# A change to a kernel

A Trainium2 kernel in Tile. Each change is traced through the code before it is run; then its result is given, and at the end why.

## The inputs

The reference program's inputs, by name, type and shape:

~~~text
x: float32 [6250, 256]
src: int32 [100000]
dst: int32 [100000]
edge_weight: float32 [100000]
L0_gnn_W: float32 [256, 256]
L0_gnn_b: float32 [256]
L0_mix_Wq: float32 [256, 256]
L0_mix_Wkv: float32 [512, 256]
L0_mix_Wproj: float32 [256, 256]
L0_mix_bproj: float32 [256]
L0_ffn_router_w: float32 [32, 256]
L0_ffn_router_b: float32 [32]
L0_ffn_W1: float32 [32, 256, 64]
L0_ffn_b1: float32 [32, 64]
L0_ffn_W2: float32 [32, 64, 256]
L0_ffn_b2: float32 [32, 256]
L1_gnn_W: float32 [256, 256]
L1_gnn_a_l: float32 [1, 4, 64]
L1_gnn_a_r: float32 [1, 4, 64]
L1_mix_kln_weight: float32 [8, 1, 32]
L1_mix_kln_bias: float32 [8, 1, 32]
L1_mix_vln_weight: float32 [8, 1, 32]
L1_mix_vln_bias: float32 [8, 1, 32]
L1_ffn_gate_w: float32 [256, 16]
L1_ffn_gate_b: float32 [16]
L1_ffn_w1: float32 [16, 256, 512]
L1_ffn_b1: float32 [16, 512]
L1_ffn_w2: float32 [16, 512, 256]
L1_ffn_b2: float32 [16, 256]
L1_ffn_gamma: float32 [256]
L1_ffn_beta: float32 [256]
~~~

## The kernel

This version passes the check below. Parts that the changes do not touch are left out, as marked.

~~~python
from contextlib import ExitStack
import concourse.bass as bass
import concourse.tile as tile
from concourse import mybir
from concourse.bass import ds
from concourse._compat import with_exitstack
F32 = mybir.dt.float32
I32 = mybir.dt.int32
U32 = mybir.dt.uint32
AF = mybir.ActivationFunctionType
OP = mybir.AluOpType
AX = mybir.AxisListType
PSUM = bass.MemoryType.PSUM
# ... lines 14 to 17 left out
P = 128
N = 6250
# ... lines 20 to 25 left out
GS = 256
NG = (E + NT * (GS - 1)) // GS
ES = NG * GS // P
# ... lines 29 to 34 left out
SC = 1024
LB = 13
GT = 32
B = P // 32
# ... lines 39 to 45 left out
def gps_kernel(ctx, tc, x, src, dst, edge_weight, g0_W, g0_b, m0_WqT, m0_WkvT, m0_WpT, m0_bp,
# ... lines 47 to 59 left out
    before = cst.tile([P, P], F32, name="before")
    nc.vector.tensor_scalar(before, iota, pcol, None, op0=OP.is_gt)
# ... lines 62 to 241 left out
        nc.vector.tensor_scalar(nt, nt, float(P), None, op0=OP.mult)
# ... lines 243 to 390 left out
        held = logits(0)
        for j, t0 in enumerate(range(0, NT, bt)):
# ... lines 393 to 566 left out
    with tc.tile_pool(name="l0", bufs=1) as lp:
# ... lines 568 to 576 left out
        with tc.tile_pool(name="w0", bufs=1) as wpl, tc.tile_pool(name="x0w", bufs=2) as xw, \
                tc.tile_pool(name="w0p", bufs=1, space=PSUM) as wps, \
                tc.tile_pool(name="x0p", bufs=2, space=PSUM) as xps:
# ... lines 580 to 648 left out
        with tc.tile_pool(name="g0w", bufs=4) as gw, tc.tile_pool(name="e0", bufs=1) as ep, \
                tc.tile_pool(name="e0t", bufs=3) as et, \
                tc.tile_pool(name="g0p", bufs=3, space=PSUM) as gps:
            def linear_attention():
                with tc.tile_pool(name="m0", bufs=1) as mp, tc.tile_pool(name="m0w", bufs=2) as mw:
# ... lines 654 to 664 left out
                    with tc.tile_pool(name="m0p", bufs=2, space=PSUM) as pps, \
                            tc.tile_pool(name="m0c", bufs=1, space=PSUM) as pcs:
                        cps = [pcs.tile([P, P + 1], F32, name=f"ctx{i}") for i in range(2)]
                        for t in range(NT):
# ... lines 669 to 671 left out
                            kv = pps.tile([P, 2 * C], F32, name="kv")
                            for c in range(2):
                                nc.tensor.matmul(kv, xT[:, c, :], wkv[:, c, :],
                                                 start=c == 0, stop=c == 1)
                            k = mw.tile([P, C], F32, name="k")
                            elu1(k, kv[:, :C], [P, C])
                            v1 = v1s[t % 3]
                            nc.scalar.copy(v1[:, :, :P], kv[:, C:].rearrange("p (h d) -> p h d", h=2))
# ... lines 680 to 688 left out
                    with tc.tile_pool(name="m0q", bufs=1, space=PSUM) as pps:
# ... lines 690 to 706 left out
                            at = mw.tile([P, 2, 4, 32], F32, name="at")
# ... lines 708 to 746 left out
    def general_sums():
        with tc.tile_pool(name="l0g", bufs=1) as lp:
# ... lines 749 to 766 left out
            with tc.tile_pool(name="u0", bufs=1) as up, tc.tile_pool(name="u0t", bufs=2) as ut, \
                    tc.tile_pool(name="u0p", bufs=1, space=PSUM) as ups:
                edge_sort(up, ut, ups)
            with tc.tile_pool(name="w0g", bufs=1) as wpl, \
                    tc.tile_pool(name="w0gp", bufs=1, space=PSUM) as wps:
                windows(wpl, wps, sw[1], 7, 0, [own0], [C], words0)
            with tc.tile_pool(name="g0gw", bufs=4) as gw, \
                    tc.tile_pool(name="g0gp", bufs=2, space=PSUM) as gps:
# ... lines 775 to 796 left out
    def experts(name, ne, nk, hid, w1_d, b1_d, w2_d, b2_d, rw_d, rb_d, ns, xs_d, ys_d, finish, beside=None):
# ... lines 798 to 800 left out
        with tc.tile_pool(name=name, bufs=1) as fp, tc.tile_pool(name=name + "w", bufs=2) as fw:
# ... lines 802 to 813 left out
            with tc.tile_pool(name=name + "p", bufs=2, space=PSUM) as pps, \
                    tc.tile_pool(name=name + "a", bufs=1) as fb:
# ... lines 816 to 823 left out
            with tc.tile_pool(name=name + "q", bufs=2, space=PSUM) as pps, \
                    tc.tile_pool(name=name + "b", bufs=1) as fb, \
                    tc.tile_pool(name=name + "v", bufs=3) as fv:
# ... lines 827 to 878 left out
    def lists1(pool, pps):
# ... lines 880 to 902 left out
        pen = pool.tile([P, SC], F32, name="pen")
        far = pen
# ... lines 905 to 911 left out
        nc.vector.tensor_tensor(pen, w, v, op=OP.is_equal)
        nc.vector.tensor_scalar(pen, pen, 1.0, -LOW, op0=OP.subtract, op1=OP.mult)
        sp = pool.tile([P, 2, SC // 32], F32, name="sp")
        nc.vector.tensor_copy(sp[:, 0], pen[:, ::32])
        nc.vector.tensor_reduce(sp[:, 1], pen.rearrange("p (j s) -> p j s", s=32)[:, :, 1:],
# ... lines 917 to 919 left out
        for d, val, s in ((pen_d, pen, SC), (q_d, sp[:, 0], SC // 32), (sp_d, sp[:, 1], SC // 32)):
# ... lines 921 to 943 left out
    def layer1_rows(ys_d):
        with tc.tile_pool(name="r1", bufs=1) as mp, tc.tile_pool(name="r1w", bufs=2) as mw, \
                tc.tile_pool(name="r1p", bufs=2, space=PSUM) as pps, \
                tc.tile_pool(name="r1l", bufs=1, space=PSUM) as lps:
# ... lines 948 to 960 left out
            with tc.tile_pool(name="li1", bufs=1) as lp:
# ... lines 962 to 965 left out
            def normed(t0):
                n = min(4, NT - t0)
                yg = mw.tile([P, 4, C], F32, name="yg")
                results(yg, ys_d, 0, t0, n)
                nc.vector.scalar_tensor_tensor(xs[:, t0:t0 + n, :], yg[:, :n, :], 0.0,
                                               xs[:, t0:t0 + n, :], op0=OP.max, op1=OP.add)
                nc.sync.dma_start(xs1_d[:, t0:t0 + n, :], xs[:, t0:t0 + n, :])
                xn = mw.tile([P, 4, C], F32, name="xn")
                layernorm(mw, xs[:, t0:t0 + n, :], xn, n)
                nc.scalar.dma_start(xr_d[:, t0:t0 + n, :], xn[:, :n, :])
                xTs = []
                for t in range(n):
                    xTs.append(turned(xn[:, t, :], "xT", 8))
                    nc.sync.dma_start(xnT_d[t0 + t], xTs[-1])
                return xTs
            def turned(a, name, bufs):
                p = pps.tile([P, 2, P], F32, name="tr", bufs=3)
                for c in range(2):
                    nc.tensor.transpose(p[:, c, :], a[:, c * P:(c + 1) * P], ident)
                o = mw.tile([P, 2, P], F32, name=name, bufs=bufs)
                nc.scalar.copy(o, p)
                return o
            ahead = normed(0)
            for t0 in range(0, NT, 4):
                xTs, ahead = ahead, normed(t0 + 4) if t0 + 4 < NT else None
                for t, xT in enumerate(xTs, t0):
                    r = rows(t)
                    hp = pps.tile([P, C], F32, name="hp")
                    for c in range(2):
                        nc.tensor.matmul(hp, xT[:, c, :], w1[:, c, :], start=c == 0, stop=c == 1)
                    h = mw.tile([P, C + 8], F32, name="h", bufs=4)
                    nc.vector.tensor_scalar(h[:, :C], hp, 0.0, None, op0=OP.min)
                    nc.vector.scalar_tensor_tensor(h[:, :C], hp, 0.0, h[:, :C],
                                                   op0=OP.max, op1=OP.add)
                    hT = turned(h, "hT", 2)
                    lr = pps.tile([P, 8], F32, name="lr")
                    for c in range(2):
                        nc.tensor.matmul(lr, hT[:, c, :], alr[:, c, :], start=c == 0, stop=c == 1)
                    nc.scalar.copy(h[:, C:], lr)
                    nc.sync.dma_start(h_d[t * P:t * P + r, :], h[:r, :CR])
                    nc.sync.dma_start(hl_d[t * P:(t + 1) * P, :], h[:, CR:])
    def order1():
        with tc.tile_pool(name="e1", bufs=1) as ep, tc.tile_pool(name="e1t", bufs=3) as et, \
                tc.tile_pool(name="e1p", bufs=1, space=PSUM) as eps_:
            for _ in edge_order(ep, et, eps_, srt1, 1):
                pass
    experts("f0", 32, 1, 64, f0_W1, f0_b1, f0_W2, f0_b2, f0_rwT, f0_rb,
            *slots_f0, layer1_rows, order1)
    xpool.close()
    with tc.tile_pool(name="g1", bufs=1) as gp, tc.tile_pool(name="g1b", bufs=2) as gw:
        idx1 = gp.tile([P, 8 * QB], I32, name="idx1")
        lo1 = gp.tile([P, 8 * QB], F32, name="lo1")
        hl = gp.tile([P, NT + 1, 4], F32, name="hl")
        nc.sync.dma_start(idx1, idx_d)
        nc.sync.dma_start(lo1, lo_d)
        nc.sync.dma_start(hl, hl_d.rearrange("(t p) k -> p t k", p=P))
        hlf = hl.rearrange("p t k -> p (t k)")
        zc = gp.tile([P, 1], F32, name="zc")
        nc.vector.memset(zc, 0.0)
        nc.scalar.copy(acc, zc.to_broadcast([P, (NT + 1) * CR]))
        with tc.tile_pool(name="g1bp", bufs=1, space=PSUM) as pps:
            exi = pps.tile([P, 2 * 4 * GT + P], F32, name="exi")
            exs = [exi[:, i * 4 * GT:(i + 1) * 4 * GT].rearrange("p (t k) -> p t k", k=4)
                   for i in range(2)]
            iop = exi[:, 8 * GT:]
            nc.vector.tensor_copy(iop, iota)
            def keys_values():
                with tc.tile_pool(name="m1", bufs=1) as mp, tc.tile_pool(name="m1w", bufs=2) as mw:
                    kw, kb = (mp.tile([P, 2], F32, name=n) for n in ("kw", "kb"))
                    vw, vb = (mp.tile([P, 2, P], F32, name=n) for n in ("vw", "vb"))
                    with nc.allow_non_contiguous_dma(reason="a word of each feature"):
                        for t, d in ((kw, m1_kw), (kb, m1_kb)):
                            nc.sync.dma_start(t, d.rearrange("(h p) -> p h", p=P))
                    for t, d in ((vw, m1_vw), (vb, m1_vb)):
                        nc.sync.dma_start(t.rearrange("p h c -> p (h c)"), bass.AP(
                            tensor=d.tensor, offset=d.offset, ap=[[0, P], [1, C]]))
                    same = mp.tile([P, P], F32, name="same")
                    nc.vector.memset(same, 0.0)
                    for j in range(4):
                        nc.vector.memset(same[32 * j:32 * j + 32, 32 * j:32 * j + 32], 1.0)
                    us = [mp.tile([P, 2, 2, P + 1], F32, name=f"u{i}") for i in range(3)]
# ... lines 1047 to 1053 stand in the diff
                            nc.sync.dma_start(xr[:, :n, :], xr_d[:, t0:t0 + n, :])
                            yield
                            heads = lambda a: a[:, :n, :].rearrange("p t (j d) -> p (t j) d", d=32)
                            over = lambda a: a[:, :8 * n, None].to_broadcast([P, 8 * n, 32])
                            sm = mw.tile([P, 16], F32, name="sm")
                            nc.vector.tensor_reduce(sm[:, :8 * n], heads(xr), AX.X, OP.add)
                            nc.vector.scalar_tensor_tensor(heads(xr), over(sm), -1.0 / 32, heads(xr),
                                                           op0=OP.mult, op1=OP.add)
                            sq = mw.tile([P, 2, C], F32, name="sq")
                            nc.scalar.activation(sq[:, :n, :], xr[:, :n, :], AF.Square)
                            yield
                            sd = mw.tile([P, 16], F32, name="sd")
                            nc.vector.tensor_reduce(sd[:, :8 * n], heads(sq), AX.X, OP.add)
                            nc.scalar.activation(sd[:, :8 * n], sd[:, :8 * n], AF.Sqrt,
                                                 scale=1.0 / 31)
                            yield
                            nc.vector.tensor_scalar(sd[:, :8 * n], sd[:, :8 * n], LN_EPS, None,
                                                    op0=OP.add)
                            nc.vector.reciprocal(sd[:, :8 * n], sd[:, :8 * n])
                            u = us[t0 // 2 % 3]
                            for t in range(n):
                                nc.vector.tensor_tensor(
                                    u[:, t, :, :P].rearrange("p h (j d) -> p h j d", d=32),
                                    xr[:, t].rearrange("p (h j d) -> p h j d", h=2, d=32),
                                    sd[:, 8 * t:8 * t + 8].rearrange("p (h j) -> p h j", h=2)
                                    [:, :, :, None].to_broadcast([P, 2, 4, 32]), op=OP.mult)
# ... lines 1080 to 1097 stand in the diff
                            nc.vector.tensor_tensor(rv, srow, vw[:, h, :], op=OP.mult)
                            nc.vector.scalar_tensor_tensor(rv, vb[:, h, :], float(N), rv,
                                                           op0=OP.mult, op1=OP.add)
                            nc.vector.scalar_tensor_tensor(kv, rv, kb[:, h:h + 1], kv,
                                                           op0=OP.mult, op1=OP.add)
                            nc.vector.scalar_tensor_tensor(kv, kv, 1.0 / N, same,
                                                           op0=OP.mult, op1=OP.mult)
                            nc.vector.tensor_add(kvm[:, h, :], kv, ident)
                            yield
            hws = [gp.tile([P, 8, 32], F32, name=f"hw{i}") for i in range(2)]
            for hw in hws:
                nc.vector.memset(hw, 0.0)
            def rows_to(t0, n):
                hg = []
                for u in range(0, n, 8):
                    h8 = gw.tile([P, 8, CR], F32, name="h8", bufs=8)
                    for i in range(min(8, n - u)):
                        t = t0 + u + i
                        gather(h8[:, i, :], h_d, idx1[:, t:t + 1])
                    hg.append(h8)
                return hg
            def own_logits(t0, n):
                pen = gw.tile([P, 33], F32, name="pen", bufs=3)
                fr = gw.tile([4, 2, GT * B], F32, name="fr", bufs=3)
                if n < GT:
                    nc.vector.memset(pen, LOW)
                for b in range(B):
                    nc.sync.dma_start(pen[32 * b:32 * b + n, :], bass.AP(
                        tensor=pen_d.tensor, offset=pen_d.offset + t0 * P + 32 * b,
                        ap=[[P, n], [1, 33]]))
                nc.sync.dma_start(fr[:, :, :n * B], bass.AP(
                    tensor=fr_d.tensor, offset=fr_d.offset + t0 * B,
                    ap=[[0, 4], [TS * B, 2], [1, n * B]]))
                brk = gw.tile([P, 2, 4, 32], F32, name="brk", bufs=3)
                for d in range(2):
                    nc.vector.tensor_copy(brk[:, d], pen[:, None, d:d + 32].to_broadcast([P, 4, 32]))
                    nc.vector.memset(brk[:, d, :, 31 * d:31 * d + 1], LOW)
                ofs = group_values(own1[1], t0 // 8, DVE, (NT - 1) * 4, (n + 7) // 8)
                hw = hws[t0 // GT % 2]
                p4 = pps.tile([32, 4 * P], F32, name="p4", bufs=1)
                nj = (n + 3) // 4
                for u in range(0, n, 8):
                    m = min(8, n - u)
                    q = (t0 + u) // 8
                    on = bass.AP(tensor=hw.tensor, offset=hw.offset + 33 * (u // 4),
                                 ap=[hw.ap[0], [33, 2], [8, 4]])
                    for k in range(2):
                        own = hlf[:, 4 * k:][:, ds(ofs[u // 8], 4)][:, None, :].to_broadcast([P, 2, 4])
                        if k == 0:
                            nc.vector.tensor_scalar(on, own, in1[0][:, q:q + 1], None, op0=OP.mult)
                        else:
                            nc.vector.scalar_tensor_tensor(on, own, in1[1][:, q:q + 1], on,
                                                           op0=OP.mult, op1=OP.add)
                    ST = gw.tile([P, 8 * P], F32, name="ST", bufs=4)
                    nc.sync.dma_start(ST[:, :m * P], bass.AP(
                        tensor=lob_d.tensor, offset=lob_d.offset + (t0 + u) * P,
                        ap=[[0, P], [1, m * P]]))
                    nc.vector.tensor_scalar(ST[:, :m * P], ST[:, :m * P], pcol, None,
                                            op0=OP.is_equal)
                    for j in range(0, m, 4):
                        w = min(4, m - j) * P
# ... lines 1159 to 1169 stand in the diff
                for b in range(B):
                    nc.sync.dma_start(alz[32 * b:32 * b + n], bass.AP(
                        tensor=al_d.tensor, offset=al_d.offset + 4 * t0 * P + 32 * b,
                        ap=[[P, n], [GT * P, 4], [1, 32]]))
                return alz
            def weigh(t0, n, hg, alz, pen, fr, brk, before_):
                z = gw.tile([P, 4, GT], F32, name="z")
                if n < GT:
                    nc.vector.memset(z, LOW)
                for u in range(0, n, 8):
                    m = min(8, n - u)
                    nc.vector.tensor_copy(z[:, :, u:u + m].rearrange("p k t -> p t k"),
                                          hg[u // 8][:, :m, C:])
                zs, zl, zt = (gw.tile([P, 4, 32], F32, name=q) for q in ("zs", "zl", "zt"))
                flat = lambda a: a.rearrange("p k s -> p (k s)")
                nc.vector.transpose(flat(zs), flat(z))
                nc.vector.tensor_add(zs, zs, alz)
                for o in (zt, zl):
                    nc.vector.scalar_tensor_tensor(o, zs, 0.2, zs, op0=OP.mult, op1=OP.max)
                def scans():
                    f = gw.tile([P, 2, 4, 32], F32, name="fv")
                    nc.vector.tensor_tensor_scan(flat(f[:, 0]), flat(brk[:, 0]), flat(zt), LOW,
                                                 op0=OP.add, op1=OP.max)
                    nc.vector.tensor_tensor_scan(flat(f[:, 1])[:, ::-1], flat(brk[:, 1])[:, ::-1],
                                                 flat(zt)[:, ::-1], LOW, op0=OP.add, op1=OP.max)
                    return f
                f = scans()
                nc.vector.tensor_copy(ends[:, 0, :4], f[:, 0, :, 31])
                nc.vector.tensor_copy(ends[:, 1, :4], f[:, 1, :, 0])
                et = gw.tile([P, 2, 32], F32, name="et")
                nc.vector.transpose(et.rearrange("p a t -> p (a t)"),
                                    ends.rearrange("p a t -> p (a t)"))
                ab = gw.tile([4, 2, GT, B], F32, name="ab")
                for b in range(B):
                    nc.vector.tensor_copy(ab[:, :, :, b], et[32 * b:32 * b + 4])
                nr = n * B
                xy = gw.tile([4, 260], F32, name="xy")
                if before_ is None:
                    nc.vector.memset(xy[:, 0:1], LOW)
                else:
                    nc.vector.tensor_copy(xy[:, 0:1], before_)
                if n < GT:
                    nc.vector.memset(xy[:, 1:], LOW)
                else:
                    nc.vector.memset(xy[:, 129 + nr:130 + nr], LOW)
                row_ = lambda a: ab[:, a].rearrange("p t b -> p (t b)")[:, :nr]
                nc.vector.tensor_tensor_scan(xy[:, 1:1 + nr], fr[:, 0, :nr], row_(0), xy[:, 0:1],
                                             op0=OP.add, op1=OP.max)
                nc.vector.tensor_tensor_scan(xy[:, 129:129 + nr][:, ::-1], fr[:, 1, :nr][:, ::-1],
                                             row_(1)[:, ::-1], LOW, op0=OP.add, op1=OP.max)
                sc = gw.tile([4, 1], F32, name="sc")
                nc.vector.tensor_tensor(sc, xy[:, 0:1], xy[:, 129:130], op=OP.max)
                nc.vector.tensor_tensor(sc, xy[:, 0:1], sc, op=OP.subtract)
                for b in range(B):
                    o = turn[32 * b:32 * b + 4]
                    nc.vector.tensor_copy(o[:, 0:2, :], bass.AP(
                        tensor=xy.tensor, offset=xy.offset + b, ap=[xy.ap[0], [130, 2], [B, 32]]))
                    nc.vector.tensor_copy(o[:, 2, :], sc.to_broadcast([4, 32]))
                tr = gw.tile([P, 3, 32], F32, name="trn")
                nc.vector.transpose(tr.rearrange("p a t -> p (a t)"),
                                    turn.rearrange("p a t -> p (a t)"))
                for a, i in ((0, 0), (1, 31)):
                    nc.vector.scalar_tensor_tensor(zt[:, :, i], tr[:, a, :4], pen[:, 32 * a:32 * a + 1],
                                                   zt[:, :, i], op0=OP.add, op1=OP.max)
                f = scans()
                nc.vector.tensor_tensor(f[:, 0], f[:, 0], f[:, 1], op=OP.max)
                nc.vector.tensor_tensor(zl, zl, f[:, 0], op=OP.subtract)
                nc.vector.transpose(flat(z), flat(zl))
                for u in range(0, n, 8):
                    m = min(8, n - u)
                    nc.scalar.activation(exs[t0 // GT % 2][:, u:u + m, :],
                                         z[:, :, u:u + m].rearrange("p k t -> p t k"), AF.Exp)
                fc = None
                if before_ is not None:
                    fc = gw.tile([P, 4], F32, name="fc")
                    nc.scalar.activation(fc, tr[:, 2, :4], AF.Exp)
                    nc.vector.tensor_scalar(fc, fc, 1.0, in1[2][:, t0 // 8:t0 // 8 + 1],
                                            op0=OP.subtract, op1=OP.mult)
                    nc.vector.tensor_scalar(fc, fc, 1.0, None, op0=OP.add)
                return xy[:, nr:nr + 1], fc
            def scaled(t0, fc):
                off = group_values(own1[0], t0 // 8, DVE, (NT - 1) * CR, 1)
                a = acc[:, ds(off[0], CR)]
                nc.vector.tensor_tensor(
                    a[:, :C].rearrange("p (k d) -> p k d", k=4),
                    a[:, :C].rearrange("p (k d) -> p k d", k=4),
                    fc[:, :, None].to_broadcast([P, 4, 64]), op=OP.mult)
                nc.vector.tensor_tensor(a[:, C:], a[:, C:], fc, op=OP.mult)
            def added(t0, pss):
                off = group_values(own1[0], t0 // 8, DVE, (NT - 1) * CR, len(pss))
                for g, ps in enumerate(pss):
                    q = t0 // 8 + g
                    for a, k in ((acc, in1[0]), (acc[:, CR:], in1[1])):
                        a = a[:, ds(off[g], CR)]
                        nc.vector.scalar_tensor_tensor(a, ps, k[:, q:q + 1], a,
                                                       op0=OP.mult, op1=OP.add)
                    yield
            def gain(t0, n, hg, fc, due):
                ex = exs[t0 // GT % 2]
                pss = []
                for u in range(0, n, 8):
                    m = min(8, n - u)
                    h8 = hg[u // 8]
                    v = h8[:, :m, :C].rearrange("p i (k d) -> p i k d", k=4)
                    nc.vector.tensor_tensor(
                        v, v, ex[:, u:u + m, :, None].to_broadcast([P, m, 4, 64]), op=OP.mult)
                    nc.scalar.copy(h8[:, :m, C:], ex[:, u:u + m, :])
                    next(due, None)
                    S = gw.tile([P, 8, P], F32, name="S", bufs=4)
                    nc.vector.tensor_tensor(
                        S[:, :m, :], iop[:, None, :].to_broadcast([P, m, P]),
                        lo1[:, t0 + u:t0 + u + m, None].to_broadcast([P, m, P]), op=OP.is_equal)
                    ps = pps.tile([P, CR], F32, name="ps", bufs=4)
                    for i in range(m):
                        nc.tensor.matmul(ps, S[:, i, :], h8[:, i, :], start=i == 0, stop=i == m - 1)
                    pss.append(ps)
                    beside.step()
                for _ in due:
                    pass
                if fc is not None:
                    scaled(t0, fc)
                return added(t0, pss)
            class Steps:
                def __init__(self, gen, rate):
                    self.gen, self.rate, self.due = gen, rate, 0.0
                def step(self):
                    self.due += self.rate
                    while self.due >= 1.0:
                        next(self.gen, None)
                        self.due -= 1.0
                def rest(self):
                    for _ in self.gen:
                        pass
            beside = Steps(keys_values(), 1.1)
            ends = gw.tile([P, 2, 32], F32, name="ends", bufs=1)
            nc.vector.memset(ends, 0.0)
            turn = gw.tile([P, 3, 32], F32, name="turn", bufs=1)
# ... lines 1307 to 1318 stand in the diff
                for _ in due:
                    pass
                beside.rest()
    def general_attention():
        pen_d = tc.dram_tile([(ES + 1) * P], F32, name="pen_g")
        q_d = tc.dram_tile([ES * B + 1], F32, name="q_g")
        sp_d = tc.dram_tile([ES * B], F32, name="sp_g")
        fr_d = tc.dram_tile([2, ES * B], F32, name="fr_g")
        with ExitStack() as ctx_edge:
            gp = ctx_edge.enter_context(tc.tile_pool(name="gg", bufs=1))
            own1 = [gp.tile([1, NG], I32, name=f"own1_{i}") for i in range(2)]
            hl = gp.tile([P, NT, 4], F32, name="hl")
            lo1 = gp.tile([P, ES], F32, name="lo1")
            idx1 = gp.tile([P, ES], I32, name="idx1")
            nc.sync.dma_start(hl, hl_d[:NT * P, :].rearrange("(t p) k -> p t k", p=P))
            def words1(pool, wi, nt, put, g, n):
                view = srtx[:(NW + 1) * GS].rearrange("(w s) -> w s", s=GS)
                raw = pool.tile([P, GS + 1], I32, name="raw", bufs=2)
                wn = pool.tile([P, 1], I32, name="wn", bufs=2)
                nc.vector.tensor_scalar(wn, wi, 1.0, None, op0=OP.add)
                gather(raw[:, 1:], view, wn)
                wb = pool.tile([P, 1], I32, name="wb", bufs=2)
                nc.vector.tensor_scalar(wb, wi, 1.0, None, op0=OP.max)
                prev = pool.tile([P, GS], I32, name="prev", bufs=2)
                gather(prev, view, wb)
                nc.vector.tensor_copy(raw[:, 0:1], prev[:, GS - 1:])
                it = pool.tile([P, GS], I32, name="it", bufs=2)
                nc.vector.tensor_scalar(it, raw[:, 1:], (1 << LB) - 1, None, op0=OP.bitwise_and)
                is_ = pool.tile([P, GS + 1], I32, name="is", bufs=2)
                nc.vector.tensor_scalar(is_, raw, LB, None, op0=OP.arith_shift_right)
                val = [pool.tile([P, GS], F32, name=f"val{k}") for k in range(2)]
                nc.vector.tensor_copy(val[0], it)
                nc.vector.tensor_scalar(val[1], is_[:, 1:], nt, float(TAG >> LB), op0=OP.subtract,
                                        op1=OP.subtract)
                put(val[0], idx1)
                put(val[1], lo1)
                pen = pool.tile([P, GS], F32, name="pen", bufs=2)
                nc.vector.tensor_tensor(pen, is_[:, 1:], is_[:, :GS], op=OP.is_equal)
                nc.vector.tensor_scalar(pen, pen, 1.0, -LOW, op0=OP.subtract, op1=OP.mult)
                sp = pool.tile([P, 2, 2 * B], F32, name="sp", bufs=2)
                nc.vector.tensor_copy(sp[:, 0, :], pen[:, ::32])
                nc.vector.tensor_reduce(sp[:, 1, :], pen.rearrange("p (j s) -> p j s", s=32)[:, :, 1:],
                                        AX.X, OP.min)
                g0 = g * P
                nc.sync.dma_start(pen_d[g0 * GS:(g0 + n) * GS].rearrange("(g s) -> g s", s=GS), pen[:n, :])
                for k, d in enumerate((q_d, sp_d)):
                    nc.sync.dma_start(d[2 * B * g0:2 * B * (g0 + n)].rearrange("(g j) -> g j", j=2 * B),
                                      sp[:n, k, :])
            with tc.tile_pool(name="w1", bufs=1) as wpl, \
                    tc.tile_pool(name="w1p", bufs=1, space=PSUM) as wps:
                windows(wpl, wps, srt1, LB + 7, TAG >> (LB + 7), own1, [4, CR], words1)
                last = wpl.tile([1, P], F32, name="last")
                nc.vector.memset(last, LOW)
                nc.sync.dma_start(pen_d[ES * P:].rearrange("(o s) -> o s", o=1), last)
                nc.sync.dma_start(q_d[ES * B:].rearrange("(o s) -> o s", o=1), last[:, 0:1])
                qs = wpl.tile([2 * B, 3, NG], F32, name="qs")
                for k, d in enumerate((q_d[:ES * B], q_d[1:], sp_d)):
                    nc.sync.dma_start(qs[:, k, :], d.rearrange("(p c) -> p c", p=2 * B))
                for k in range(2):
                    nc.vector.tensor_add(qs[:, k, :], qs[:, k, :], qs[:, 2, :])
                    nc.sync.dma_start(fr_d[k:k + 1, :].rearrange("o (p c) -> p (o c)", p=2 * B),
                                      qs[:, k, :])
            nc.vector.memset(acc, 0.0)
            hlf = hl.rearrange("p t k -> p (t k)")
            with tc.tile_pool(name="g1b", bufs=2) as gw, \
                    tc.tile_pool(name="g1bp", bufs=2, space=PSUM) as pps:
                def onehot(t0, m):
                    S = gw.tile([P, 4, P], F32, name="S", bufs=3)
                    nc.vector.tensor_tensor(
                        S[:, :m, :], iota[:, None, :].to_broadcast([P, m, P]),
                        lo1[:, t0:t0 + m, None].to_broadcast([P, m, P]), op=OP.is_equal)
                    return S
                def fetch(t0, n):
                    hg = []
                    for u in range(0, n, 8):
                        h8 = gw.tile([P, 8, CR], F32, name="hg", bufs=8)
                        for i in range(min(8, n - u)):
                            t = t0 + u + i
                            gather(h8[:, i, :], h_d, idx1[:, t:t + 1])
                        hg.append(h8)
                    pen = gw.tile([P, 33], F32, name="pen")
                    fr = gw.tile([4, 2, GT * B], F32, name="fr")
                    cq = gw.tile([P, 2], F32, name="cq")
                    if n < GT:
                        nc.vector.memset(pen, LOW)
                    for b in range(B):
                        nc.sync.dma_start(pen[32 * b:32 * b + n, :], bass.AP(
                            tensor=pen_d.tensor, offset=pen_d.offset + t0 * P + 32 * b,
                            ap=[[P, n], [1, 33]]))
                    nc.sync.dma_start(fr[:, :, :n * B], bass.AP(
# ... lines 1409 to 1412 left out
                    brk = gw.tile([P, 2, 4, 32], F32, name="brk")
                    for d in range(2):
                        nc.vector.tensor_copy(brk[:, d], pen[:, None, d:d + 32].to_broadcast([P, 4, 32]))
                        nc.vector.memset(brk[:, d, :, 31 * d:31 * d + 1], LOW)
# ... lines 1417 to 1435 left out
                    return hg, pe, pen, fr, cq, brk
                def weigh(t0, n, hg, pe, pen, fr, cq, brk, before_):
# ... lines 1438 to 1450 left out
                    def scans():
                        f = gw.tile([P, 2, 4, 32], F32, name="fv")
                        nc.vector.tensor_tensor_scan(flat(f[:, 0]), flat(brk[:, 0]), flat(zt), LOW,
                                                     op0=OP.add, op1=OP.max)
                        nc.vector.tensor_tensor_scan(flat(f[:, 1])[:, ::-1], flat(brk[:, 1])[:, ::-1],
# ... lines 1456 to 1477 left out
                    nc.vector.tensor_tensor_scan(xy[:, 1:1 + nr], fr[:, 0, :nr], row_(0), xy[:, 0:1],
                                                 op0=OP.add, op1=OP.max)
                    nc.vector.tensor_tensor_scan(xy[:, 129:129 + nr][:, ::-1], fr[:, 1, :nr][:, ::-1],
# ... lines 1481 to 1492 left out
                    for a, i in ((0, 0), (1, 31)):
                        nc.vector.scalar_tensor_tensor(zt[:, :, i], tr[:, a, :4], pen[:, 32 * a:32 * a + 1],
# ... lines 1495 to 1504 left out
                    if before_ is not None:
                        fc = gw.tile([P, 4], F32, name="fc")
                        nc.scalar.activation(fc, tr[:, 2, :4], AF.Exp)
                        nc.vector.tensor_scalar(fc, fc, 1.0, cq[:, 1:2], op0=OP.subtract, op1=OP.mult)
                        nc.vector.tensor_scalar(fc, fc, 1.0, None, op0=OP.add)
                        off = group_values(own1[1], t0 // 2, DVE, (NT - 1) * CR, 1)
                        a = acc[:, ds(off[0], CR)]
                        nc.vector.tensor_tensor(
                            a[:, :C].rearrange("p (k d) -> p k d", k=4),
                            a[:, :C].rearrange("p (k d) -> p k d", k=4),
                            fc[:, :, None].to_broadcast([P, 4, 64]), op=OP.mult)
                        nc.vector.tensor_tensor(a[:, C:], a[:, C:], fc, op=OP.mult)
# ... lines 1517 to 1539 left out
                chunks = [(t, min(GT, ES - t)) for t in range(0, ES, GT)]
                held, most = fetch(*chunks[0]), None
                for i, (t0, n) in enumerate(chunks):
                    ahead = fetch(*chunks[i + 1]) if i + 1 < len(chunks) else None
                    most = weigh(t0, n, *held, most)
# ... lines 1545 to 1553 left out
    for t0 in range(0, NT, CH):
        nc.sync.dma_start(xs[:, t0:t0 + CH, :], xs1_d[:, t0:t0 + CH, :])
    def expert_pairs(ne, nk, hid, w1_d, b1_d, w2_d, b2_d, rw_d, rb_d, ns, xs_d, ys_d):
# ... lines 1557 to 1559 left out
        with ExitStack() as ctx1:
# ... lines 1561 to 1566 left out
            with tc.tile_pool(name="f1w", bufs=1) as wp_:
# ... lines 1568 to 1572 left out
                with tc.tile_pool(name="f1a", bufs=2) as fw, tc.tile_pool(name="f1b", bufs=1) as fb, \
                        tc.tile_pool(name="f1p", bufs=2, space=PSUM) as pps:
# ... lines 1575 to 1610 left out
                with tc.tile_pool(name="f1x", bufs=1) as fb, tc.tile_pool(name="f1v", bufs=2) as fv, \
                        tc.tile_pool(name="f1q", bufs=2, space=PSUM) as pps:
# ... lines 1613 to 1667 left out
            with tc.tile_pool(name="f1f", bufs=2) as fw:
# ... lines 1669 to 1691 left out
def _program(inputs):
# ... lines 1693 to 1696 left out
    for name in _INS:
# ... lines 1698 to 1704 left out
        args.append(nc.dram_tensor(f"in_{name}", a.shape, mybir.dt.from_np(a.dtype),
                                   kind="ExternalInput").ap())
    args.append(nc.dram_tensor("out_0", (N, C), F32, kind="ExternalOutput").ap())
# ... lines 1708 to 1715 left out
~~~

## The check

Each version is built for the chip and then run in the instruction-level simulator with its race detector on. The run must end, and the outputs must be finite and agree with the reference within bounds. A version can fail by a data race, a semaphore race, a deadlock, NaN or inf, wrong values, a read of memory that it has not written, or a refusal by the build. The simulator fills memory that was never written with NaN and refuses most reads of bytes that still belong to an earlier tile. Tile gives a tile its slot at its first write; tiles of one tag take their slots in the order in which the code first writes them, while other ready work may be reordered; a deadlock over slots is found when the kernel is built.

## Change 1, to the kernel above

~~~diff
--- before.py
+++ after.py
@@ -1047,7 +1047,7 @@
                     for u in us:
                         nc.vector.memset(u[:, :, :, P:], 1.0)
                     with tc.tile_pool(name="m1c", bufs=1, space=PSUM) as pcs:
-                        kvp = [pcs.tile([P, P + 1], F32, name=f"kv{i}") for i in range(2)]
+                        kvp = [pcs.tile([P, 2 * P + 1], F32, name=f"kv{i}") for i in range(2)]
                         for t0 in range(0, NT, 2):
                             n = min(2, NT - t0)
                             xr = mw.tile([P, 2, C], F32, name="xr", bufs=3)
@@ -1080,18 +1080,18 @@
                             for t in range(n):
                                 r = rows(t0 + t)
                                 for h in range(2):
-                                    nc.tensor.matmul(kvp[h], u[:r, t, h, :P], u[:r, t, h, :],
+                                    nc.tensor.matmul(kvp[h][:, :P + 1], u[:r, t, h, :P], u[:r, t, h, :],
                                                      start=t0 + t == 0, stop=t0 + t == NT - 1)
                             yield
                         for h in range(2):
                             kv = mw.tile([P, P], F32, name="kvs")
                             su = mw.tile([P, 1], F32, name="su")
-                            nc.vector.tensor_copy(su, kvp[h][:, P:])
+                            nc.vector.tensor_copy(su, kvp[h][:, P:P + 1])
                             nc.vector.tensor_tensor(kv, kvp[h][:, :P], vw[:, h, :], op=OP.mult)
                             nc.vector.scalar_tensor_tensor(kv, vb[:, h, :], su, kv,
                                                            op0=OP.mult, op1=OP.add)
                             nc.vector.tensor_scalar(kv, kv, kw[:, h:h + 1], None, op0=OP.mult)
-                            srow = pps.tile([P, P], F32, name="p4", bufs=1)
+                            srow = kvp[h][:, P + 1:]
                             nc.tensor.matmul(srow, su.to_broadcast([P, P]), ident,
                                              start=True, stop=True)
                             rv = mw.tile([P, P], F32, name="rv")
@@ -1159,11 +1159,11 @@
                         i = (u + j) // 4
                         nc.tensor.matmul(p4[:, :w], hw[:, i, :], ST[:, j * P:j * P + w],
                                          start=i == 0, stop=i == nj - 1)
+                return p4, pen, fr, brk
+            def own_part(t0, n, p4):
                 a4 = gw.tile([32, 4 * P], F32, name="a4")
                 nc.scalar.copy(a4, p4)
                 nc.scalar.dma_start(al_d[t0 // GT].rearrange("k (j s) -> (k j) s", s=4 * P), a4)
-                return pen, fr, brk
-            def own_part(t0, n):
                 alz = gw.tile([P, 4, 32], F32, name="alz")
                 if n < GT:
                     nc.vector.memset(alz, 0.0)
@@ -1307,12 +1307,14 @@
             nc.vector.memset(turn, 0.0)
             chunks = [(t, min(GT, TS - t)) for t in range(0, TS, GT)]
             with tc.manual_schedule():
-                hgs, lgs, most, due = [], [], None, iter(())
+                hgs, lgs, als, most, due = [], [], [], None, iter(())
                 for i in range(len(chunks) + 2):
                     if i >= 2:
                         t0, n = chunks[i - 2]
-                        most, fc = weigh(t0, n, hgs[i - 2], own_part(t0, n), *lgs[i - 2], most)
+                        most, fc = weigh(t0, n, hgs[i - 2], als[i - 2], *lgs[i - 2][1:], most)
                         due = gain(t0, n, hgs[i - 2], fc, due)
+                    if 1 <= i <= len(chunks):
+                        als.append(own_part(*chunks[i - 1], lgs[i - 1][0]))
                     if i < len(chunks):
                         hgs.append(rows_to(*chunks[i]))
                         lgs.append(own_logits(*chunks[i]))
~~~

### Trace

1. Hunks, in order.
 (a) `kvp` tiles widen from 129 to 257 fp32 columns, in PSUM pool `m1c`, bufs=1, names kv0 and kv1.
 (b) The accumulating matmul now writes `kvp[h][:, :P + 1]`; `su` reads `kvp[h][:, P:P + 1]`; `srow` becomes `kvp[h][:, P + 1:]` instead of a `pps` tile of tag p4.
 (c) `own_logits` returns `p4, pen, fr, brk` right after its matmuls. The copy to `a4` and the DMA into `al_d` move to `own_part(t0, n, p4)`.
 (d) The driver adds the list `als`. `own_part` for chunk i-1 runs in trip i, after weigh/gain of i-2 and before `rows_to`/`own_logits` of i. `weigh` takes `als[i - 2]` and `*lgs[i - 2][1:]`.

2. PSUM space. `exi` is 2*4*32+128 = 384 fp32 = 1536 bytes, one bank. p4 is 4*128*4 = 2048 bytes, one bank with bufs=1. `ps` with bufs=4 holds four banks (CR is not printed, but a [P, CR] matmul output must fit one bank). kv0 and kv1 are 257*4 = 1028 bytes each, under 2048, so one bank each. The total is 1+1+4+2 = 8 banks. Since PSUM tiles are padded to a bank, the total has not moved.

3. Shapes in hunk (b). The moving operand `u[:r, t, h, :]` has 129 columns and the output `[:, :129]` has 129. `[:, 128:129]` is one column, matching `su` [P, 1]. `[:, 129:]` of 257 is 128 columns; `ident` gives 128 and `rv` and `vw[:, h, :]` are 128 wide. Output M is 128 from `su.to_broadcast([P, P])`. The start is byte 516, a multiple of 4, and the end is 1028, so a single bank. `rv` has one PSUM input, which is legal for VectorE.

4. Does the `srow` matmul's `start=True` destroy the accumulated sums? The Trainium skill, on PSUM, says the flag clears the written bits over the whole 2 KiB bank in the quadrants written, not the data. The sums of `kvp[h]` received their last matmul at `start=t0 + t == 0, stop=t0 + t == NT - 1` with t0=48, t=0, before the `for h` loop. No later matmul adds to columns 0..128. For h=0 only kv0's bank is cleared; kv1 is another bank and its group is finished too. Columns 129..256 are first written by this matmul and fully covered on 128 partitions. Nothing reads columns 0..128 after it: `su` and `kv` read them above it in program order, and `rv` reads `srow` only. The values hold.

5. Can the `srow` matmul run beside a DVE read in the same bank? It needs `su`, which the first DVE copy produces, but the next DVE line `nc.vector.tensor_tensor(kv, kvp[h][:, :P], vw[:, h, :], op=OP.mult)` still reads the bank, at disjoint columns. The byte ranges do not overlap, so a tracker by address would leave a bank collision here. The dependency tracking of the tile layer goes by bank for two engines within one tensor, and both accesses are in tensor kv{h}. The matmul therefore waits for that read. The `rv` read waits for the matmul as a true dependency. This closes on the bank-level rule; it is the one new pairing that byte tracking alone would not order.

6. Lifetime of p4, bufs=1. Trip 0: `own_logits(chunk 0)` writes p4. Trip 1: `own_part(chunk 0)` copies it with `nc.scalar.copy(a4, p4)`, then `own_logits(chunk 1)` writes the next p4. Trip 2: weigh(0), gain(0), `own_part(1)`, `own_logits(2)`. In every trip the last reader of the old tile is written before the first writer of the new one. In trip len(chunks) `own_part` consumes the last p4 and no new one follows.

7. Does anything ask for a p4 slot while one is held across the trips? In gain, `beside.step()` advances `keys_values`. Its former request was `srow = pps.tile(... name="p4", bufs=1)`, which with p4 of chunk i-1 held until after gain(i-2) would have waited for a later-written copy. That request is gone. Remaining `pps` users in the scope are `exi`, `ps` and p4 itself. No slot cycle results.

8. Queue cycle? In trip i, ACT reaches the `a4` copy after gain(i-2)'s ACT work and waits for chunk i-1's matmuls. Those need `hw` (DVE) and `ST` (SP DMA), all written in trip i-1. The SP loads of `alz` wait for the `al_d` DMA on the ACT queue, which waits for the copy. Later `ST` loads queue behind them, but they serve chunk i, not i-1. Every wait points to earlier program text.

9. `al_d` round trip. The write `al_d[t0 // GT]` goes out from ACT and the four reads from SP now follow immediately. The Trainium skill, on DMA, says one DMA does not order another; the completion semaphore must be waited for. Is that wait present? Both accesses use `al_d`'s tensor, and the tile layer tracks read-after-write through its access history and emits the semaphores. A hand-built AP carries the same `tensor`. Where `al_d` is declared is left out; the AP's tensor and range are the same as before, and a tracked edge does not depend on distance. The range check: the offset 4*t0*P for t0=32 is 16384, equal to one chunk of 4*32*128; the reads reach k*4096 + t*128 + s inside it. Rows (k j) of 512 elements by 32 fill exactly 16384. A residual risk is only that this edge was formerly hidden by distance.

10. `alz` slots, bufs=2. Trip 2: weigh reads als[0], then `own_part(1)` writes the second tile. Trip 3: weigh reads als[1], then `own_part(2)` writes into the slot of als[0], already read. At most two are live. In the last chunk with n < 32, the memset of 0.0 precedes the DMAs in the same tile. `a4` is consumed by its DMA in the same call.

11. Indices. Trip 1 appends als[0] from chunks[0] and lgs[0][0]. Trip 2 reads als[0] before appending als[1]. Trip len(chunks) appends the last; trip len(chunks)+1 reads als[len-1]. `own_part(*chunks[i - 1], lgs[i - 1][0])` gives t0, n, p4. `*lgs[i - 2][1:]` gives pen, fr, brk, in weigh's order `alz, pen, fr, brk, before_`.

12. Other tags. pen, fr and brk have bufs=3: `weigh(i-2)` still precedes `own_logits(i)`, so i-2 is done as i is written. h8 has 8 slots, four per full chunk, with gain(i-2) before `rows_to(i)`. The two `hws` alternate; chunk i rewrites the buffer of chunk i-2, whose matmuls are earlier on PE and tracked. No DVE register use moved: `own_part` calls no `group_values`.

13. Is the `a4` copy reading unwritten p4 columns? The copy spans [32, 512] as before; the first matmul i=0 writes w = min(4, m-j)*P = 512 columns for any chunk of at least four columns. TS is not printed, but the copy's operands and the matmul widths are unaltered and no dependence on old slot contents is added, since reads of another tile's bytes were already refused.

14. Weighing. Slots, banks, indices and accumulation flags all close. The riskiest new access is the `srow` matmul into the bank DVE is still reading, closed by bank-level ordering within one tensor; after it comes the nearer `al_d` write and read, closed by the tracked DRAM dependency. The forecast is that the version passes.

Verdict before the run: it passes the check (chance of passing: 90 in 100).

### Result

The version passed the check. It also gave the right result on a Trainium2 chip.

## Why change 1 passed

A near version deadlocked:

~~~text
DeadlockException: Deadlock detected!
Tile p4_33197 (needed by I-33198, InstMatmult from kernel.py::1095) is waiting for a slot of tag 'p4' (without tag= or offset=, a tile's tag is its name) of pool 'g1bp' (bufs=1); all of that tag's slots are held by p4_33094.
If the tiles on a line above must be live at the same time, raise bufs= for their tag or give some of them another tag.
  line 1715, in kernel: nc, arrays = _program(inputs)
  line 1710, in _program: with tile.TileContext(nc) as tc:
~~~

From that version to this one:

~~~diff
--- before.py
+++ after.py
@@ -1048,5 +1048,5 @@
                         nc.vector.memset(u[:, :, :, P:], 1.0)
                     with tc.tile_pool(name="m1c", bufs=1, space=PSUM) as pcs:
-                        kvp = [pcs.tile([P, P + 1], F32, name=f"kv{i}") for i in range(2)]
+                        kvp = [pcs.tile([P, 2 * P + 1], F32, name=f"kv{i}") for i in range(2)]
                         for t0 in range(0, NT, 2):
                             n = min(2, NT - t0)
@@ -1081,5 +1081,5 @@
                                 r = rows(t0 + t)
                                 for h in range(2):
-                                    nc.tensor.matmul(kvp[h], u[:r, t, h, :P], u[:r, t, h, :],
+                                    nc.tensor.matmul(kvp[h][:, :P + 1], u[:r, t, h, :P], u[:r, t, h, :],
                                                      start=t0 + t == 0, stop=t0 + t == NT - 1)
                             yield
@@ -1087,10 +1087,10 @@
                             kv = mw.tile([P, P], F32, name="kvs")
                             su = mw.tile([P, 1], F32, name="su")
-                            nc.vector.tensor_copy(su, kvp[h][:, P:])
+                            nc.vector.tensor_copy(su, kvp[h][:, P:P + 1])
                             nc.vector.tensor_tensor(kv, kvp[h][:, :P], vw[:, h, :], op=OP.mult)
                             nc.vector.scalar_tensor_tensor(kv, vb[:, h, :], su, kv,
                                                            op0=OP.mult, op1=OP.add)
                             nc.vector.tensor_scalar(kv, kv, kw[:, h:h + 1], None, op0=OP.mult)
-                            srow = pps.tile([P, P], F32, name="p4", bufs=1)
+                            srow = kvp[h][:, P + 1:]
                             nc.tensor.matmul(srow, su.to_broadcast([P, P]), ident,
                                              start=True, stop=True)
~~~

The easiest place to break is tag p4, which has bufs=1. After the change, `own_logits` returns `p4` before `nc.scalar.copy(a4, p4)` has been written. Chunk i-1's tile stays held through weigh and gain of chunk i-2 in the next trip, until `own_part` copies it. Inside that span gain calls `beside.step()`, which advances `keys_values`.

In the near version that generator still ran `srow = pps.tile([P, P], F32, name="p4", bufs=1)`. The message shows the result: the InstMatmult of p4_33197, the `srow` matmul, waits while p4_33094 holds the only slot. The holder is likely a chunk's logits tile, whose releasing copy is written later. The message gives the rule: tiles that must be live together need separate slots.

`srow = kvp[h][:, P + 1:]` removes the request. It uses columns 129 to 256 of a 257-column tile, 1028 bytes, so the bank count stays at 1 + 1 + 4 + 2 = 8.

Sharing the bank is safe. The Trainium skill's PSUM page says a starting matmul clears written bits, not data, and the sums in columns 0 to 128 are complete by then. The DVE read of `kvp[h][:, :P]` is kept apart from the matmul by Tile's bank-level tracking within one tensor.

The trace in hindsight. Step 7 decided it: it named the former p4 request reached through `beside.step()` while a chunk's p4 is held, which is exactly the near version's deadlock. Steps 2 to 5 closed the cost of moving `srow`. Step 9 relied on a left-out declaration of `al_d` and step 13 on the unprinted TS. The passing run settles both for the checked inputs. The order in step 5 rests on the bank-level rule, since the two accesses touch disjoint bytes and nothing printed says that the check would report a bank collision; the separate chip run also gave the right result.

To carry over. When a change holds a bufs=1 tile longer, look for requests of the same tag inside the new span, including those in generators stepped there. If such a request moves into a spare part of another PSUM bank, check that the sums already there are complete and that accesses to the bank are ordered.
